# A change to a kernel

A Trainium2 kernel in raw Bass. Each change is traced through the code before it is run; then its result is given, and at the end why.

## The inputs

From the reference program:

~~~python
kernel_name = 'mk_prb_d2_jaxref_r8_b1c2cc'
~~~

The reference program's inputs, by name, type and shape:

~~~text
L0_attn_x: float32 [8, 256, 256]
L0_attn_W: float32 [256, 256]
L0_attn_lam_logit: float32 [4]
L0_attn_eta: float32 [4]
L0_attn_gamma: float32 [256]
L0_attn_beta: float32 [256]
L0_ffn_Wg: float32 [8, 256, 256]
L0_ffn_Wu: float32 [8, 256, 256]
L0_ffn_Wd: float32 [8, 256, 256]
L0_ffn_Ga: float32 [2, 256, 64]
L0_ffn_Gb: float32 [2, 64, 256]
L0_ffn_Ua: float32 [2, 256, 64]
L0_ffn_Ub: float32 [2, 64, 256]
L0_ffn_Da: float32 [2, 256, 64]
L0_ffn_Db: float32 [2, 64, 256]
L0_ffn_Wr: float32 [256, 8]
L0_ffn_temperature: float32 [1]
L1_attn_Wr: float32 [256, 256]
L1_attn_Wk: float32 [256, 256]
L1_attn_Wv: float32 [256, 256]
L1_attn_Wo: float32 [256, 256]
L1_attn_decay: float32 [256]
L1_attn_gn_weight: float32 [256]
L1_attn_gn_bias: float32 [256]
L1_ffn_gate_w: float32 [8, 256]
L1_ffn_expert_w: float32 [8, 256, 256]
L1_ffn_expert_b: float32 [8, 256]
~~~

## The kernel

This version passes the check below. Parts that the changes do not touch are left out, as marked.

~~~python
import math
from contextlib import ExitStack
import numpy as np
import concourse.bass as bass
from concourse import mybir
from concourse.alu_op_type import AluOpType as ALU
F32 = mybir.dt.float32
F32R = mybir.dt.float32r
I32 = mybir.dt.int32
U32 = mybir.dt.uint32
ACT = mybir.ActivationFunctionType
AX = mybir.AxisListType
P = 128
BATCH, TIME, D = 8, 256, 256
E = 8
# ... lines 16 to 18 left out
GB = 2
GT = GB * TIME
TILES = GT // P
GROUPS = BATCH // GB
LAST = GROUPS - 1
SCAN_AT = (5, 5, 5, 5)
NORM_AT = (4, 5, 5, 5)
REGION = LAST * GT
PIECES = 2 * LAST * GT // P + E - 1
SPARE = PIECES * P
UNITS = (PIECES + 1) // 2
UNIT_TILES = [range(2 * u, min(2 * u + 2, PIECES)) for u in range(UNITS)]
STAGES = 8
RINGS = 8
WIDE_UNITS = range(4, 9)
# ... lines 34 to 41 stand in the diff
LOWER = 0.5 - math.log(4.0 / 3.0)
LOWER_LOGIT = math.log(LOWER / (1.0 - LOWER))
ORDER = (2, 3, 4, 5, 6, 7, 0, 1)
NAMES = [f"gate{ORDER[0]}", f"up{ORDER[0]}"]
for _s in range(1, E):
    NAMES += [f"gate{ORDER[_s]}", f"up{ORDER[_s]}", f"down{ORDER[_s - 1]}"]
    if _s == SCAN_AT[0]:
        NAMES += ["mix"]
NAMES = NAMES[:-1] + ["r", "k", "v"] + NAMES[-1:] + [f"down{ORDER[E - 1]}", "o"] + [f"expert{_e}" for _e in range(E)]
WHERE = {name: n for n, name in enumerate(NAMES)}
MATS = len(NAMES)
WHOLE = slice(0, TILES)
# ... lines 54 to 59 left out
assert sorted(CHUNK_OF) == list(range(MATS))
# ... lines 61 to 69 left out
        self.eng, self.sem, self.count = eng, sem, 0
# ... lines 71 to 74 left out
def build(nc, x, weights, lora_gu, lora_down, small, bias, gamma_row, beta_row, sorted_rows, returned, part, out):
    ctx = ExitStack()
    with ctx:
        def sb(name, shape, dt=F32):
            return ctx.enter_context(nc.sbuf_tensor(name, shape, dt))
        def sem(name):
            return ctx.enter_context(nc.semaphore(name))
# ... lines 82 to 85 left out
        w_raw = nc.alloc_sbuf_tensor_at("w_raw", [P, MATS, KC * D], F32, offset=w_lo_at)
        routers = sb("routers", [P, 2, KC, 2, E], F32R)
        toep_hi = sb("toep_hi", [P, TIME], F32R)
        toep_lo = sb("toep_lo", [P, TIME], F32R)
        gamma = sb("gamma", [P, D])
        beta = sb("beta", [P, D])
        carry_gain = sb("carry_gain", [P, KC, TIME])
        small_in = sb("small_in", [P, SMALL])
        router_raw = small_in[:, 0:2 * KC * E].rearrange("p (n e) -> p n e", e=E)
        lam = small_in[:, 2 * KC * E:2 * KC * E + 2 * SCANS].rearrange("p (a k) -> p a k", a=2)
        temp = small_in[:, 2 * KC * E + 2 * SCANS:2 * KC * E + 2 * SCANS + 1]
        channel = small_in[:, SMALL - 3 * KC:SMALL].rearrange("p (n c) -> p n c", n=3)
        decay, norm_w, norm_b = channel[:, 0, :], channel[:, 1, :], channel[:, 2, :]
# ... lines 99 to 105 stand in the diff
        rows = [sb(f"rows{n}", [P, TILES, D]) for n in range(2)]
        ln = sb("ln", [P, TILES, D])
        xT_hi = sb("xT_hi", [P, KC, GT], F32R)
        xT_lo = sb("xT_lo", [P, KC, GT], F32R)
        y_at = nc.sbuf_base
        sb("y_area", [P, 2, KC, GT])
        yT_hi = nc.alloc_sbuf_tensor_at("yT_hi", [P, KC, GT], F32R, offset=y_at)
        yT_lo = nc.alloc_sbuf_tensor_at("yT_lo", [P, KC, GT], F32R, offset=y_at + KC * GT * 4)
        gu_factors = nc.alloc_sbuf_tensor_at("gu_factors", [P, 4, D], F32, offset=y_at)
        down_factors = nc.alloc_sbuf_tensor_at("down_factors", [RANK, 4, D], F32, offset=y_at + 4 * D * 4)
        scan_part = nc.alloc_sbuf_tensor_at("scan_part", [P, TILES, D], F32, offset=y_at)
        z_hi = yT_hi[:, :, :].rearrange("p k (b d) -> p k b d", b=GB)
        z_lo = yT_lo[:, :, :].rearrange("p k (b d) -> p k b d", b=GB)
        mid = sb("mid", [P, KC, GT])
        mid_hi = sb("mid_hi", [P, 2, KC, GT], F32R)
# ... lines 121 to 129 stand in the diff
        spot = gates_row[:, 112:112 + 2 * TILES * E].rearrange("p (t j e) -> p t j e", j=2, e=E)
        hot = sb("hot", [P, TILES, 2, E])
        slots = sb("slots", [P, LAST * TILES, 2], U32)
        slot_f = gates_row[:, 240:240 + 2 * TILES].rearrange("p (t j) -> p t j", j=2)
        base = sb("base", [P, E])
        row_gain = sb("row_gain", [P, TILES, 2])
        row_shift = sb("row_shift", [P, TILES, 2])
        def spent(name, cols):
            return w_raw[0:1, WHERE[name], cols]
        tile_id = spent("down2", slice(0, 32))
        passed = spent("down2", slice(32, 256)).rearrange("p (i e) -> p i e", e=E - 1)
        passed_tiles = spent("down2", slice(256, 480)).rearrange("p (i e) -> p i e", e=E - 1)
        filled = spent("down3", slice(0, E))
        ends = spent("down3", slice(E, 2 * E))
        ones = spent("down3", slice(2 * E, 3 * E))
        owner = spent("down3", slice(32, 64))
        start = spent("down3", slice(64, 96))
        owner_at = spent("down3", slice(128, 160)).bitcast(I32)
        rows_at = spent("down3", slice(160, 192)).bitcast(I32)
        to_row = w_raw[:, WHERE["down3"], 256:288].bitcast(U32)
        spare_row = w_raw[:, WHERE["down3"], 288:320]
        def over(label, tile_at, name, width, count=1):
            return nc.alloc_sbuf_tensor_at(label, [P, count * width], F32, offset=tile_at + WHERE[name] * KC * D * 4)
# ... lines 153 to 196 left out
        sums = sb("sums", [P, TILES])
# ... lines 198 to 206 left out
        G0, U0, G1, U1, D0, D1, M0, M1 = [
            ctx.enter_context(nc.psum_tensor(n, [P, 512], F32))
            for n in ("G0", "U0", "G1", "U1", "D0", "D1", "M0", "M1")]
        GU = [G0, U0, G1, U1]
        DN = [D0, D1]
        MT = [M0, M1]
        LORA_PS = [G1, U1, D0, D1, M0, M1]
        LORA_FACTORS = [(gu_factors, 0), (gu_factors, 0), (gu_factors, RANK), (gu_factors, RANK),
                        (down_factors, 0), (down_factors, 0)]
        chunk_loaded = [sem(f"chunk_loaded{n}") for n in range(len(CHUNKS))]
        lora_gu_loaded = [sem(f"lora_gu_loaded{e}") for e in range(2)]
        lora_down_loaded = sem("lora_down_loaded")
        small_loaded = sem("small_loaded")
        warm_made = sem("warm_made")
        table_loaded = sem("table_loaded")
        x_shift_ready = sem("x_shift_ready")
        xn_act_ready = sem("xn_act_ready")
        beta_loaded = sem("beta_loaded")
# ... lines 225 to 230 stand in the diff
        stored = sem("stored")
        const_made = sem("const_made")
        lam_tanh = sem("lam_tanh")
        decay_tanh = sem("decay_tanh")
        toep_made = sem("toep_made")
        picks_made = sem("picks_made")
        lora_ps = sem("lora_ps")
        lora_held = sem("lora_held")
        lora_added = sem("lora_added")
        high_ready = sem("high_ready")
        vector_low_ready = sem("vector_low_ready")
# ... lines 242 to 282 left out
        gatesT_ps = sem("gatesT_ps")
        gatesT_ready = sem("gatesT_ready")
# ... lines 285 to 292 left out
        att_lo_ready = sem("att_lo_ready")
        y_ps = sem("y_ps")
        y_added = sem("y_added")
        proj_ps = sem("proj_ps")
# ... lines 297 to 325 left out
        def at(g, per, n):
            return g * per + n
        def w_at(tile, name, k, cols=slice(0, D)):
            return tile[:, WHERE[name], k, cols]
        def load_x(eng, g, half):
            source = x[bass.ds(g * GT + half * 2 * P, 2 * P), :]
# ... lines 332 to 335 left out
        def half_cols(h):
            return slice(h * TIME, (h + 1) * TIME)
        def per_batch(a):
            return a.rearrange("p (b t) -> p b t", b=GB)
        def att_of(g):
            return att if g < LAST else att_late
        def att_hi_of(g):
            return yT_hi if g < LAST else mid_hi[:, 1, :, :]
        def att_lo_of(g):
            return yT_lo if g < LAST else mid_lo[:, 1, :, :]
        def late_banks(g):
            return MT if g < LAST else DN
        def proj_at(g, t):
            if g < LAST:
                return MT[t // 2][:, (t % 2) * D:(t % 2 + 1) * D]
            return (DN + MT)[t][:, 0:D]
        def unit_banks(u):
            if u < WIDE_UNITS.start:
                return MT
            return (GU[2 + u % 2] if u in WIDE_UNITS else MT[u % 2]), DN[(u + 1) % 2]
        def logitT(layer):
            return weighted[1][:, 2 * layer, 0:P]
        def logit_parts(bank):
            return bank[:, 0:P].rearrange("p (t c) -> p t c", t=TILES)[:, :, 0:2 * E]
        def logit0_bank(g):
            return D0 if g else M0
        def logit1_bank(g):
            return D1 if g < LAST else U0
        def unit_loads(u):
# ... lines 365 to 367 left out
        def side_by_side(rows_in, first):
            return rows_in[first:first + GT, :].rearrange("(p t) d -> p t d", t=TILES)
# ... lines 370 to 373 left out
        def _(sp):
            def load_chunk(c):
                first, end = CHUNKS[c]
                sp.dma_start(w_raw[:, first:end, :], weights[:, first:end, :]).then_inc(chunk_loaded[c], 16)
            def load_gu(e):
                rows = slice(e * RANK, (e + 1) * RANK)
                sp.dma_start(gu_factors[rows, :, :], lora_gu[rows, :, :]).then_inc(lora_gu_loaded[e], 16)
            load_x(sp, 0, 0)
            load_gu(0)
            load_gu(1)
            for c in range(6):
                load_chunk(c)
# ... lines 386 to 394 stand in the diff
            sp.wait_ge(xn_ready, 2)
            for half in range(2):
                load_x(sp, 1, half)
            sp.wait_ge(toep_made, 1)
            sp.dma_start(gamma[:, :], gamma_row[:, :].partition_broadcast(P)).then_inc(gamma_loaded, 16)
            sp.wait_ge(zero_made, 1)
# ... lines 401 to 406 stand in the diff
                    sp.dma_start(part[g * GT + t * P:g * GT + (t + 1) * P, :], rows[g % 2][:, t, :])\
                        .then_inc(part_stored, 16)
                sp.wait_ge(part_stored, at(g, 16 * TILES, 16 * TILES))
            for g in range(2):
                sp.wait_ge(att_lo_ready, at(g, KC, KC))
                for half in range(2):
                    source = x[(g + 2) * GT + half * 2 * P:(g + 2) * GT + (half + 1) * 2 * P, :]
                    sp.dma_start(ln[:, 2 * half:2 * half + 2, :], source.rearrange("(t p) d -> p t d", p=P))\
                        .then_inc(norm_x_loaded[half], 16)
                store_part(g)
                for half in range(2):
                    load_x(sp, g + 2, half)
            sp.wait_ge(table_ready, 1)
# ... lines 420 to 422 left out
            sp.wait_ge(scattered, at(LAST, 16 * 2 * TILES, 0))
            def load_unit(u):
                for i, n in enumerate(UNIT_TILES[u]):
                    sp.dma_start(stage[u % STAGES][:, i, :], sorted_rows[bass.ds(at_row[n], P), :])\
                        .then_inc(unit_loaded[u % STAGES], 16)
            for u in range(STAGES):
                sp.wait_ge(gu_ps, at(LAST, 4 * E, 8 if u < STAGES // 2 else 16))
                load_unit(u)
            def load_part(g):
                sp.dma_start(sums_of[g], side_by_side(part, g * GT)).then_inc(part_loaded[g], 16)
            sp.wait_ge(gu_ps, at(LAST, 4 * E, 24))
# ... lines 434 to 436 left out
            sp.wait_ge(gu_ps, at(LAST, 4 * E, 28))
            load_part(LAST - 1)
            for u in range(STAGES, UNITS):
                sp.wait_ge(unit_T_ps, u - STAGES + 1)
                sp.wait_ge(to_row_made, u - STAGES + 1)
                load_unit(u)
            for n in range(RINGS):
                sp.wait_ge(made_stored[n], stored_by(UNITS, n))
            for g in range(LAST):
                sp.dma_start(fetched[g], side_by_side(returned, SPARE + REGION + g * GT)).then_inc(fetched_rows[g], 16)
            for n in range(2 * LAST):
                g, pair = n // 2, slice(2 * (n % 2), 2 * (n % 2) + 2)
                sp.wait_ge(summed, n + 1)
                sp.dma_start(side_by_side(out, g * GT)[:, pair, :], sums_of[g][:, pair, :]).then_inc(stored, 16)
            sp.wait_ge(stored, 16 * (2 * LAST + TILES))
        @block.gpsimd
        def _(pool):
            nc.gpsimd.memset(ident[:, :], 0.0).then_inc(const_made, 1)
# ... lines 455 to 461 stand in the diff
            nc.gpsimd.affine_select(out=carry_gain[:, 0, :], in_=carry_gain[:, 0, :],
                                    compare_op=ALU.not_equal, fill=1.0, base=0, pattern=[[-1, TIME]],
                                    channel_multiplier=1).then_inc(const_made, 1)
            def add_beta(g):
                pool.wait_ge(xn_ready, at(g, 2, 2))
                pool.wait_ge(xn_act_ready, at(g, 2, 2))
                for half in range(2):
                    pool.wait_ge(x_loaded[half], at(g, 16, 16))
                for t in range(TILES):
                    last = nc.gpsimd.tensor_tensor(rows[g % 2][:, t, :], rows[g % 2][:, t, :], beta[:, :], ALU.add)
                last.then_inc(beta_added, 1)
            def split_low(first, end):
                for n in range(first, end):
                    pool.wait_ge(high_ready, n + 1)
                    flat = w_lo[:, n, :, :].rearrange("p k d -> p (k d)")
                    nc.gpsimd.tensor_tensor(flat, w_raw[:, n, :],
                                            w_hi[:, n, :, :].rearrange("p k d -> p (k d)").bitcast(F32),
                                            ALU.subtract).then_inc(pool_low_ready, 1)
# ... lines 480 to 485 left out
                nc.gpsimd.dma_start(w_raw[:, first:end, :], weights[:, first:end, :], accum_op=ALU.add)\
                    .then_inc(chunk_loaded[CHUNK_OF[first]], 16)
            pool.wait_ge(picks_made, 1)
            split_low(5, 7)
            pool.wait_ge(routed, 1)
            split_low(7, 14)
            pool.wait_ge(beta_loaded, 16)
            pool.wait_ge(down_added, at(0, 2 * E, 2 * FIRST_BETA))
            for t in range(TILES):
                ins = nc.gpsimd.tensor_tensor(rows[0][:, t, :], rows[0][:, t, :], beta[:, :], ALU.add)
            ins.then_inc(beta_added, 1)
# ... lines 497 to 519 stand in the diff
                        pool.wait_ge(down_added, at(g, 2 * E, 2 * (E - 2) + (t // 2 + 1 if g < LAST else 0)))
                    nc.gpsimd.tensor_tensor(rows[g % 2][:, t, :], rows[g % 2][:, t, :], scan_part[:, t, :], ALU.add)\
                        .then_inc(scan_added, 1)
            def att_low(g):
                for c in range(KC):
                    pool.wait_ge(att_hi_ready, at(g, KC, c + 1))
                    nc.gpsimd.tensor_tensor(per_batch(att_lo_of(g)[:, c, :]), att_of(g)[:, c, :, :],
                                            per_batch(att_hi_of(g)[:, c, :]).bitcast(F32), ALU.subtract)\
                        .then_inc(att_lo_ready, 1)
            steps = Chain(pool, chosen_step)
            def count_chosen(g):
                pool.wait_ge(gap_ready, g + 1)
# ... lines 532 to 538 left out
            def number_tokens(g):
                pool.wait_ge(cleared, 16 * (E + 1))
                pool.wait_ge(scattered, at(g, 16 * 2 * TILES, 0))
                for j in range(2):
                    nc.gpsimd.iota(weighted[j][:, :, D], pattern=[[P, TILES]], base=SPARE + j * REGION + g * GT,
                                   channel_multiplier=1, allow_small_or_imprecise_dtypes=True)\
# ... lines 545 to 562 left out
            def join(g):
                pool.wait_ge(part_loaded[g], 16)
                nc.gpsimd.dma_start(sums_of[g], side_by_side(returned, SPARE + g * GT), accum_op=ALU.add)\
                    .then_inc(joined[g], 16)
            def add_fetched(n):
                g, pair = n // 2, slice(2 * (n % 2), 2 * (n % 2) + 2)
# ... lines 569 to 572 left out
            for g in range(GROUPS):
                if g == LAST:
                    pool.wait_ge(down_ps, at(LAST, 2 * E, 4))
                    nc.gpsimd.iota(spare_row, pattern=[[P, 32]], base=0, channel_multiplier=1,
# ... lines 577 to 582 left out
                if g < LAST:
                    count_chosen(g)
                    number_tokens(g)
                    if g == LAST - 1:
                        pool.wait_ge(down_ps, at(LAST, 2 * E, 2))
                        nc.gpsimd.iota(tile_id, pattern=[[1, 32]], base=0, channel_multiplier=0,
# ... lines 589 to 605 left out
        def _(pe):
# ... lines 607 to 620 left out
            def lora(i):
                src, row = LORA_FACTORS[i]
                a, b = src[row:row + RANK, 2 * (i % 2), :], src[row:row + RANK, 2 * (i % 2) + 1, :]
# ... lines 624 to 627 left out
            def transpose_x(g):
                for k in range(KC):
                    for t in range(TILES):
# ... lines 631 to 635 left out
                        ins = nc.tensor.transpose(MT[k][:, t * P:(t + 1) * P], ln[:, t, k * P:(k + 1) * P],
                                                  ident[:, :])
                    ins.then_inc(xT_ps, 1)
            def router_start(bank, layer, hi, lo, done):
                for n, (part, k) in enumerate([(part, k) for part in (hi, lo) for k in range(KC)]):
                    if layer and part is lo and k == 0:
                        pe.wait_ge(yT_lo_ready, done[1] * KC)
                    ins = nc.tensor.matmul(bank[0:2 * E, :], routers[:, layer, k, :, :].rearrange("p a e -> p (a e)"),
                                           part[:, k, :], start=n == 0, stop=n == 2 * KC - 1)
                ins.then_inc(done[0], 1)
            def router_end(bank, layer, g):
                pe.wait_ge(logitT_copied[layer], g + 1)
                nc.tensor.transpose(bank[:, 0:P], logitT(layer), ident[:, :])\
                    .then_inc(logit1_ps if layer else logit0_ps, 1)
            def scan_input(g):
                need("mix")
                for b in range(GB):
                    for half in range(2):
                        cols = slice((2 * b + half) * P, (2 * b + half + 1) * P)
                        ins = passes(MT[b][:, half * D:(half + 1) * D],
                                     [(xT_hi[:, k, cols], xT_lo[:, k, cols], w_at(w_hi, "mix", k),
# ... lines 657 to 665 left out
            def first_product(up):
                n = WHERE[NAMES[up]]
                cols = slice(0, P)
                for k in range(KC):
                    pe.wait_ge(high_ready, n + 1)
                    pe.wait_ge(xT_hi_ready, k + 1)
                    nc.tensor.matmul(GU[up][:, :], w_hi[:, n, k, cols], xT_hi[:, k, :], start=k == 0, stop=False)
                for k in range(KC):
                    pe.wait_ge(vector_low_ready, n + 1)
                    nc.tensor.matmul(GU[up][:, :], w_lo[:, n, k, cols], xT_hi[:, k, :], start=False, stop=False)
                for k in range(KC):
                    pe.wait_ge(xT_lo_ready, k + 1)
                    ins = nc.tensor.matmul(GU[up][:, :], w_hi[:, n, k, cols], xT_lo[:, k, :], start=False,
                                           stop=k == KC - 1)
                ins.then_inc(gu_ps, 1)
            def gate_up(g, e, chunks=range(KC), between=None):
                for q in [2 * c + up for c in chunks for up in range(2)]:
# ... lines 683 to 692 left out
                    passes(GU[q][:, :], [(w_at(w_hi, name, k, slice(c * P, (c + 1) * P)),
                                          w_at(w_lo, name, k, slice(c * P, (c + 1) * P)),
                                          xT_hi[:, k, :], xT_lo[:, k, :]) for k in range(KC)])\
                        .then_inc(gu_ps, 1)
            def down(g, e):
                need(f"down{ORDER[e]}")
                pe.wait_ge(mid_lo_ready, at(g, 2 * E, 2 * e + 2))
                for t in range(TILES):
# ... lines 701 to 704 left out
                    cols = slice(t * P, (t + 1) * P)
                    ins = passes(DN[t // 2][:, (t % 2) * D:(t % 2 + 1) * D],
                                 [(mid_hi[:, e % 2, k, cols], mid_lo[:, e % 2, k, cols],
# ... lines 708 to 710 left out
            def project_rkv_half(g, h):
                cols = half_cols(h)
                for name, bank in (("r", GU[2 * h]), ("k", GU[2 * h + 1]), ("v", DN[h])):
                    if name == "v":
                        pe.wait_ge(unit_evicted, WIDE_UNITS.stop - 1 + h)
                    for c in range(KC):
                        ins = passes(bank[:, half_cols(c)], [(w_at(w_hi, name, k, slice(c * P, (c + 1) * P)),
                                                              w_at(w_lo, name, k, slice(c * P, (c + 1) * P)),
                                                              yT_hi[:, k, cols], yT_lo[:, k, cols])
                                                             for k in range(KC)])
                    ins.then_inc(rkv_ps, 1)
            def transpose_y(g):
                for t in range(TILES):
                    pe.wait_ge(yn_ready, at(g, TILES, t + 1))
                    for k in range(KC):
                        ins = nc.tensor.transpose(MT[k][:, t * P:(t + 1) * P], ln[:, t, k * P:(k + 1) * P],
                                                  ident[:, :])
                        if t == TILES - 1:
                            ins.then_inc(yT_ps, 1)
            def logits(g):
# ... lines 731 to 737 stand in the diff
                nc.tensor.matmul(seen, ahead, chosen.rearrange("p t e -> p (t e)"), start=False, stop=True)\
                    .then_inc(rank_ps, 1)
            def unit_transpose(u):
                bank = unit_banks(u)[0]
                pe.wait_ge(unit_loaded[u % STAGES],
                           unit_loads(u))
                if u:
                    pe.wait_ge(unit_lo_ready, u if u < WIDE_UNITS.start else u - 1)
                for i in range(len(UNIT_TILES[u])):
                    for k in range(KC):
                        ins = nc.tensor.transpose(bank[:, (2 * k + i) * P:(2 * k + i + 1) * P],
                                                  stage[u % STAGES][:, i, k * P:(k + 1) * P], ident[:, :])
# ... lines 750 to 764 left out
            def project_rkv(g, c, tiles=WHOLE):
                cols = slice(tiles.start * P, tiles.stop * P)
                pe.wait_ge(silu_ready, at(g + 1, 2 * E, c + 1))
                pe.wait_ge(mid_ready, at(g + 1, 2 * E, c + 1))
                for name, bank in (("r", GU[2 * c]), ("k", GU[2 * c + 1]), ("v", DN[c])):
# ... lines 770 to 777 left out
                    passes(bank[:, cols], [(w_at(w_hi, name, k, slice(c * P, (c + 1) * P)),
                                            w_at(w_lo, name, k, slice(c * P, (c + 1) * P)),
                                            yT_hi[:, k, cols], yT_lo[:, k, cols]) for k in range(KC)])\
                        .then_inc(rkv_ps, 1)
            def expert_pair(g, job):
# ... lines 783 to 786 left out
                bank = (GU + MT)[job % 6]
# ... lines 788 to 793 left out
                cols = slice(t * P, (t + 1) * P)
                first = WHERE[f"expert{2 * pair}"]
                passes(bank[:, :].rearrange("p (e d) -> p e d", e=2),
                       [(yT_hi[:, k, cols], yT_lo[:, k, cols],
                         w_hi[:, first:first + 2, k, :], w_lo[:, first:first + 2, k, :]) for k in range(KC)])\
                    .then_inc(y_ps, 1)
            def moments(g, step):
                pe.wait_ge(moments_ready, at(g, 2, step + 1))
                bank = late_banks(g)[1]
                src = mv_g[:, :, 0] if step == 0 else spread_g[:, :]
                nc.tensor.matmul(bank[:, 4 * step:4 * step + GB], mean_w, src, start=True, stop=True)\
                    .then_inc(moments_ps, 1)
            def transpose_gates(g):
# ... lines 807 to 816 stand in the diff
                pe.wait_ge(gatesT_ready, at(g, 1, 1))
                pe.wait_ge(att_lo_ready, at(g, KC, KC))
                for t in range(TILES):
                    cols = slice(t * P, (t + 1) * P)
# ... lines 821 to 827 stand in the diff
            pe.wait_ge(warm_made, 1)
            for _ in range(WARMUPS):
                nc.tensor.matmul(M0[:, :], xT_lo[:, 0, 0:P], xT_lo[:, 0, :], start=True, stop=True)
            for i in range(LORA_HELD):
                if i % 2 == 0:
                    pe.wait_ge(lora_gu_loaded[i // 2], 16)
                lora(i)
            pe.wait_ge(const_made, 5)
            transpose_x(0)
            first_product(0)
            pe.wait_ge(routers_ready, 1)
            router_start(M0, 0, xT_hi, xT_lo, (logitT_ps[0], 1))
# ... lines 840 to 954 left out
        def _(act):
            def copy(o, i):
                return nc.scalar.activation(o, i, ACT.Copy)
            load_x(act, 0, 1)
            act.dma_start(small_in[:, :], small[:, :]).then_inc(small_loaded, 16)
            def high(n):
# ... lines 961 to 964 left out
                copy(w_hi[:, n, :, :].rearrange("p k d -> p (k d)"), w_raw[:, n, :]).then_inc(high_ready, 1)
            def hold_lora(i):
                act.wait_ge(lora_ps, i + 1)
                copy(w_raw[:, WHERE[LORA_NAMES[i]], :], LORA_PS[i][:, :]).then_inc(lora_held, 1)
            def x_high(g):
                for k in range(KC):
                    act.wait_ge(xT_ps, at(g, KC, k + 1))
                    copy(xT_hi[:, k, :], MT[k][:, :]).then_inc(xT_hi_ready, 1)
            def z_high(g):
                for b in range(GB):
                    act.wait_ge(z_ps, at(g, GB, b + 1))
                    copy(z_hi[:, :, b, :], halves_of(MT[b])).then_inc(z_hi_ready, 1)
# ... lines 977 to 981 left out
            def mid_high(g, e, c):
                act.wait_ge(mid_ready, at(g, 2 * E, 2 * e + c + 1))
                copy(mid_hi[:, e % 2, c, :], mid[:, c, :]).then_inc(mid_hi_ready, 1)
            def logits_out(g, layer):
# ... lines 986 to 990 left out
                for t in range(TILES):
                    ins = copy(logitT(layer)[32 * t:32 * t + 2 * E, :], bank[0:2 * E, t * P:(t + 1) * P])
# ... lines 993 to 1002 left out
            def scan_norm(g):
                act.wait_ge(scan_stats_ready, at(g, 1, 1))
                for t in range(TILES):
                    nc.scalar.activation(scan_part[:, t, :], MT[t % 2][:, (t // 2) * D:(t // 2 + 1) * D],
                                         ACT.Identity, scale=rstd_h[:, t:t + 1], bias=shift_h[:, t:t + 1])\
                        .then_inc(scan_normed, 1)
            def x_norm(g):
                act.wait_ge(x_shift_ready, at(g, 1, 1))
                for t in (2, 3):
                    nc.scalar.activation(ln[:, t, :], norm_source(g)[:, t, :], ACT.Identity, scale=rstd0[:, t:t + 1],
                                         bias=shift0[:, t:t + 1]).then_inc(xn_act_ready, 1)
# ... lines 1014 to 1047 left out
            def tanh_gap(g):
                act.wait_ge(gap_ready, at(g, 1, 1))
                nc.scalar.activation(th1[:, :], gap[:, :], ACT.Tanh, scale=0.5).then_inc(th1_ready, 1)
            def weigh(g, tiles):
                act.wait_ge(row_gain_ready, g + 1)
                act.wait_ge(cleared, 16 * (E + 1))
                act.wait_ge(scattered, at(g, 16 * 2 * TILES, 0))
                for t in tiles:
                    for j in range(2):
                        nc.scalar.activation(weighted[j][:, t, 0:D], rows[g % 2][:, t, :], ACT.Identity,
                                             scale=row_gain[:, t, j:j + 1], bias=row_shift[:, t, j:j + 1])\
# ... lines 1059 to 1065 stand in the diff
                    nc.scalar.activation(att_of(g)[:, c, b, :], att_of(g)[:, c, b, :], ACT.Identity,
                                         scale=gain_g[:, c, b:b + 1], bias=shift_g[:, c, b:b + 1])\
                        .then_inc(normed, 1)
            def att_high(g, c):
                act.wait_ge(normed, at(g, 4, GB * (c + 1)))
                copy(per_batch(att_hi_of(g)[:, c, :]), att_of(g)[:, c, :, :]).then_inc(att_hi_ready, 1)
            def unit_high(u):
                act.wait_ge(unit_T_ps, u + 1)
                if u >= 2:
                    act.wait_ge(unit_ps, u - 1)
                n = len(UNIT_TILES[u])
                copy(pieceT_hi[u % 2][:, :, 0:n, :],
                     unit_banks(u)[0][:, :].rearrange("p (k i s) -> p k i s", k=KC, i=2)[:, :, 0:n, :])\
                    .then_inc(unit_hi_ready, 1)
            def unit_out(u):
# ... lines 1081 to 1084 left out
                copy(made[u % RINGS][:, 0:n, :], unit_banks(u)[1][:, 0:n * D].rearrange("p (i d) -> p i d", i=n))\
# ... lines 1086 to 1090 left out
            def group(g, nxt):
# ... lines 1092 to 1127 left out
                def y_high():
                    for k in range(KC):
                        act.wait_ge(yT_ps, at(g, KC, k + 1))
                        copy(yT_hi[:, k, :], MT[k][:, :]).then_inc(yT_hi_ready, 1)
# ... lines 1132 to 1145 left out
                else:
# ... lines 1147 to 1167 left out
                    for t in range(TILES):
                        act.wait_ge(result_ready, at(g, TILES, t + 1))
                        act.dma_start(out[g * GT + t * P:g * GT + (t + 1) * P, :], rows[g % 2][:, t, :])\
# ... lines 1171 to 1174 left out
        def _(dve):
# ... lines 1176 to 1204 left out
            def low(o, i, hi):
                return v.tensor_tensor(o, i, hi.bitcast(F32), ALU.subtract)
# ... lines 1207 to 1215 left out
            def x_norm(g, last_stats):
# ... lines 1217 to 1221 left out
                for t in range(2):
                    v.tensor_scalar(ln[:, t, :], norm_source(g)[:, t, :], mv0[:, t, 0:1], rstd0[:, t:t + 1],
                                    ALU.subtract, ALU.mult).then_inc(xn_ready, 1)
            def x_low(g):
                for k in range(KC):
                    dve.wait_ge(xT_hi_ready, at(g, KC, k + 1))
                    low(xT_lo[:, k, :], MT[k][:, :], xT_hi[:, k, :]).then_inc(xT_lo_ready, 1)
            def z_low(g):
                for b in range(GB):
                    dve.wait_ge(z_hi_ready, at(g, GB, b + 1))
                    low(z_lo[:, :, b, :], halves_of(MT[b]), z_hi[:, :, b, :]).then_inc(z_lo_ready, 1)
            def scan_stats(g):
                dve.wait_ge(h_ps, at(g, 2, 2))
                norm_stats(scan, [MT[t % 2][:, (t // 2) * D:(t // 2 + 1) * D] for t in range(TILES)],
# ... lines 1236 to 1281 left out
            def route_end(g):
                front(v.tensor_tensor(zone[:, :, :], picked[:, :, 0, :], picked[:, :, 1, :], ALU.add))
                front(v.tensor_tensor(fall, fall, zone[:, :, :], ALU.mult))
                def norm(row):
                    front(v.tensor_reduce(sums[:, :], row, AX.X, ALU.add))
# ... lines 1287 to 1354 left out
            def y_out(g):
                for t in range(TILES):
                    v.tensor_scalar(ln[:, t, :], rows[g % 2][:, t, :], mv1[:, t, 0:1], rstd1[:, t:t + 1],
                                    ALU.subtract, ALU.mult).then_inc(yn_ready, 1)
            def y_low(g):
                for k in range(KC):
                    dve.wait_ge(yT_hi_ready, at(g, KC, k + 1))
                    low(yT_lo[:, k, :], MT[k][:, :], yT_hi[:, k, :]).then_inc(yT_lo_ready, 1)
            def gates_start(g):
# ... lines 1364 to 1370 left out
                v.tensor_tensor(gap[:, :], top_v[:, :, 0], top_v[:, :, 1], ALU.subtract).then_inc(gap_ready, 1)
# ... lines 1372 to 1383 left out
            def find_places(g):
                dve.wait_ge(rank_ps, g + 1)
                seen = M0[:, 0:(TILES + 1) * E].rearrange("p (t e) -> p t e", e=E)
                back(v.scalar_tensor_tensor(place[:, :, :], seen[:, 0:TILES, :], float(P),
                                            base[:, :].unsqueeze(1).broadcast_to([P, TILES, E]), ALU.mult, ALU.add))
                v.scalar_tensor_tensor(base[:, :], seen[:, TILES, :], float(P), base[:, :], ALU.mult, ALU.add)\
# ... lines 1390 to 1394 left out
            def make_table():
# ... lines 1396 to 1399 left out
                setup(v.scalar_tensor_tensor(filled, only, -float(REGION), base[0:1, :], ALU.mult, ALU.add))
# ... lines 1401 to 1410 left out
                setup(v.tensor_tensor(start, tile_id, start, ALU.subtract))
# ... lines 1412 to 1418 left out
                if u >= 2:
                    dve.wait_ge(unit_ps, u - 1)
                low(pieceT_lo[u % 2][:, :, 0:n, :],
                    unit_banks(u)[0][:, :].rearrange("p (k i s) -> p k i s", k=KC, i=2)[:, :, 0:n, :],
                    pieceT_hi[u % 2][:, :, 0:n, :]).then_inc(unit_lo_ready, 1)
                find_returns(u)
            def find_returns(u):
                tiles = UNIT_TILES[u]
                dve.wait_ge(ids_made, 2)
                dve.wait_ge(unit_loaded[u % STAGES], unit_loads(u))
                v.tensor_tensor(to_row[:, tiles.start:tiles.stop], stage[u % STAGES][:, 0:len(tiles), D],
# ... lines 1430 to 1437 stand in the diff
                    .then_inc(gates_ready, 1)
            def attention_start(g, c):
                dve.wait_ge(rkv_ps, at(g, 6, 3 * c + 2))
                v.tensor_tensor(att[:, c, :, :], GU[2 * c + 1][:, :].rearrange("p (b t) -> p b t", b=GB),
                                carry_gain[:, c, :].unsqueeze(1).broadcast_to([P, GB, TIME]), ALU.mult)\
                    .then_inc(k_used, 1)
                dve.wait_ge(rkv_ps, at(g, 6, 3 * c + 3))
                dve.wait_ge(k_used, at(g, KC, c + 1))
                v.tensor_tensor(att[:, c, :, :], att[:, c, :, :],
                                DN[c][:, :].rearrange("p (b t) -> p b t", b=GB), ALU.mult).then_inc(v_used, 1)
            def attention_end(g, c):
# ... lines 1449 to 1466 left out
            def moments_middle(g):
                dve.wait_ge(moments_ps, at(g, 2, 1))
                back(v.tensor_copy(mean_g[:, :], late_banks(g)[1][:, 0:GB]))
                back(v.tensor_tensor(spread_g[:, :], mv_g[:, :, 0], mean_g[:, :], ALU.subtract))
# ... lines 1471 to 1473 left out
            def moments_end(g):
                dve.wait_ge(moments_ps, at(g, 2, 2))
                rsqrt(back, rstd_g[:, :], late_banks(g)[1][:, 4:4 + GB], 4 * GN_EPS, GB)
# ... lines 1477 to 1480 left out
                v.tensor_tensor(shift_g[:, :, :], norm_b.unsqueeze(2).broadcast_to([P, KC, GB]),
                                shift_g[:, :, :], ALU.subtract).then_inc(gain_ready, 1)
            def pair_add(g, job):
                pair, t = job // TILES, job % TILES
                dve.wait_ge(y_ps, job + 1)
                for i in range(2):
                    if i:
                        back(ins)
                    ins = v.scalar_tensor_tensor(rows[g % 2][:, t, :], (GU + MT)[job % 6][:, i * D:(i + 1) * D],
                                                 gates[:, t, 2 * pair + i:2 * pair + i + 1], rows[g % 2][:, t, :],
                                                 ALU.mult, ALU.add)
                ins.then_inc(y_added, 1)
            def result(g):
                if g < LAST:
                    dve.wait_ge(weighted_ready, at(g, 2 * TILES, 2 * TILES))
                else:
                    dve.wait_ge(y_added, JOBS)
                for t in range(TILES):
                    if g == LAST or t % 2 == 0:
                        dve.wait_ge(proj_ps, at(g, TILES, t + 1 if g == LAST else t + 2))
                    v.tensor_tensor(rows[g % 2][:, t, :], rows[g % 2][:, t, :], proj_at(g, t), ALU.add)\
                        .then_inc(result_ready, 1)
            def make_scan_matrix(scans):
                if 0 in scans:
                    dve.wait_ge(lam_tanh, 1)
                    dve.wait_ge(const_made, 5)
                    setup(v.tensor_scalar(lam[:, 0, :], lam[:, 0, :], 0.5, 0.5, ALU.mult, ALU.add))
                unit, run = carry_gain[:, 0, :], carry_gain[:, 1, :]
                for k in scans:
                    setup(v.tensor_tensor_scan(run, lam[:, 0, k:k + 1].broadcast_to([P, TIME]), unit, 0.0,
                                               ALU.mult, ALU.add))
                    setup(v.scalar_tensor_tensor(gamma[:, :], run, lam[:, 1, k:k + 1],
                                                 gamma[:, :] if k else unit, ALU.mult, ALU.add))
                if SCANS - 1 in scans:
# ... lines 1515 to 1527 left out
            def split_routers():
                dve.wait_ge(small_loaded, 16)
                setup(v.reciprocal(inv_temp[:, :], temp))
                hi, lo = [routers[:, :, :, part, :].rearrange("p n k e -> p (n k) e") for part in range(2)]
# ... lines 1532 to 1546 left out
            setup(v.tensor_scalar(base[:, :], expert_id[:, :], float(REGION), None, ALU.mult))
# ... lines 1548 to 1675 left out
def kernel(L0_attn_x, L0_attn_W, L0_attn_lam_logit, L0_attn_eta, L0_attn_gamma, L0_attn_beta, L0_ffn_Wg,
           L0_ffn_Wu, L0_ffn_Wd, L0_ffn_Ga, L0_ffn_Gb, L0_ffn_Ua, L0_ffn_Ub, L0_ffn_Da, L0_ffn_Db, L0_ffn_Wr,
           L0_ffn_temperature, L1_attn_Wr, L1_attn_Wk, L1_attn_Wv, L1_attn_Wo, L1_attn_decay,
           L1_attn_gn_weight, L1_attn_gn_bias, L1_ffn_gate_w, L1_ffn_expert_w, L1_ffn_expert_b):
    import concourse.bacc as bacc
    from concourse.bass_utils import run_bass_kernel_spmd
    a = np.asarray
# ... lines 1683 to 1687 left out
    weights = np.ascontiguousarray(
        np.stack([mats[n] for n in NAMES]).reshape(MATS, KC, P, D).transpose(2, 0, 1, 3).reshape(P, MATS, KC * D))
    def factors(pairs):
        return np.stack([m for first, second in pairs for m in (a(first).T, a(second))], axis=1)
    lora_gu = np.concatenate([factors([(a(L0_ffn_Ga)[e], a(L0_ffn_Gb)[e]), (a(L0_ffn_Ua)[e], a(L0_ffn_Ub)[e])])
                              for e in range(2)], axis=0)
    lora_down = factors([(a(L0_ffn_Da)[e], a(L0_ffn_Db)[e]) for e in range(2)])
    router = np.stack([a(L0_ffn_Wr).reshape(KC, P, E), a(L1_ffn_gate_w).T.reshape(KC, P, E)]).transpose(2, 0, 1, 3)
    channel = np.stack([a(L1_attn_decay), a(L1_attn_gn_weight), a(L1_attn_gn_bias)]).reshape(3, KC, P)\
        .transpose(2, 0, 1)
    rows = np.concatenate([a(L0_attn_lam_logit).reshape(-1), a(L0_attn_eta).reshape(-1),
                           a(L0_ffn_temperature).reshape(-1)])
    small = np.concatenate([router.reshape(P, -1), np.broadcast_to(rows, (P, rows.size)), channel.reshape(P, -1)],
                           axis=1)
    arrays = {
        "x": a(L0_attn_x).reshape(BATCH * TIME, D),
        "weights": weights,
# ... lines 1705 to 1711 stand in the diff
    arrays = {k: np.ascontiguousarray(v) for k, v in arrays.items()}
    nc = bacc.Bacc("TRN2", target_bir_lowering=False, num_devices=1, dynamic_dma_scratch_size=4096)
    args = [nc.dram_tensor(k, v.shape, mybir.dt.from_np(v.dtype), kind="ExternalInput").ap()
            for k, v in arrays.items()]
    out = nc.dram_tensor("out", (BATCH * TIME, D), F32, kind="ExternalOutput").ap()
    sorted_rows = nc.dram_tensor("sorted_rows", (E * REGION + P, D + 1), F32).ap()
    returned = nc.dram_tensor("returned", (SPARE + 2 * REGION, D), F32).ap()
    part = nc.dram_tensor("part", (REGION, D), F32).ap()
    build(nc, *args, sorted_rows, returned, part, out)
    r = run_bass_kernel_spmd(nc, [arrays], core_ids=[0])
    return r.results[0]["out"].reshape(BATCH, TIME, D)
~~~

## The check

Each version is built for the chip and then run in the instruction-level simulator with its race detector on. The run must end, and the outputs must be finite and agree with the reference within bounds. A version can fail by a data race, a semaphore race, a deadlock, NaN or inf, wrong values, a read of memory that it has not written, or a refusal by the build. The simulator fills memory that was never written with NaN and refuses most reads of bytes that still belong to an earlier tile. The race detector takes semaphore waits and drains, with what follows from them, as order. Queue order serves between TensorE's matmuls and transposes, except in the row-tile case below; on another engine it does not order a compute instruction's write after an earlier compute instruction's read, whatever the distance. It also counts as data races, when nothing orders them, two engines on one PSUM bank and 32-partition quadrant, reads included; two matmuls from different row tiles of one tiling mode into one bank and quadrant; and two Pool instructions in which different Q7 cores both read or both write the same 16 partitions, the cores being counted from each operand's start partition. A wait on an engine's compute instruction covers its earlier compute instructions. Most reads of SBUF or PSUM bytes last written under another tensor's name are refused, padding included.

## Change 1, to the kernel above

~~~diff
--- before.py
+++ after.py
@@ -34,8 +34,9 @@
 SCANS = 4
 PAIRS = E // 2
 JOBS = PAIRS * TILES
-BIAS_ROWS = (0, 32, 64)
-BIAS_K = 96
+BIAS_PARTS = 3
+BIAS_K = 32
+assert BIAS_K * TILES == P
 LN_EPS = 1e-5
 GN_EPS = 1e-5
 CENTER = 1.0 / math.e
@@ -99,7 +100,7 @@
         inv_temp = sb("inv_temp", [P, 1])
         ident = sb("ident", [P, P])
         expert_id = sb("expert_id", [P, E])
-        bias_w = sb("bias_w", [BIAS_K, D], F32R)
+        bias_w = sb("bias_w", [P, D], F32R)
         bias_raw = sb("bias_raw", [P, D])
         mean_w = bias_raw[:, 0:P]
         ahead = bias_raw[:, P:2 * P]
@@ -121,9 +122,9 @@
         mid_lo = sb("mid_lo", [P, 2, KC, GT], F32R)
         r_at = nc.sbuf_base
         r_half = sb("r_half", [P, GT])
-        gatesT = nc.alloc_sbuf_tensor_at("gatesT", [BIAS_K, GT], F32R, offset=r_at)
-        gates_row = sb("gates_row", [P, TILES * BIAS_K])
-        gates_wide = gates_row[:, :].rearrange("p (t c) -> p t c", t=TILES)
+        gatesT = nc.alloc_sbuf_tensor_at("gatesT", [P, P], F32R, offset=r_at)
+        gates_row = sb("gates_row", [P, 248])
+        gates_wide = gates_row[:, 0:P]
         chosen = gates_row[:, 0:(TILES + 1) * E].rearrange("p (t e) -> p t e", e=E)
         chosen_ahead = gates_row[:, 40:40 + (TILES + 1) * E].rearrange("p (t e) -> p t e", e=E)
         place = gates_row[:, 80:80 + TILES * E].rearrange("p (t e) -> p t e", e=E)
@@ -225,6 +226,7 @@
         gamma_loaded = sem("gamma_loaded")
         bias_loaded = sem("bias_loaded")
         bias_made = sem("bias_made")
+        bias_placed = sem("bias_placed")
         routers_ready = sem("routers_ready")
         routed = sem("routed")
         x_loaded = [sem(f"x_loaded{h}") for h in range(2)]
@@ -386,9 +388,7 @@
             sp.dma_start(beta[:, :], beta_row[:, :].partition_broadcast(P)).then_inc(beta_loaded, 16)
             load_chunk(6)
             sp.dma_start(down_factors[:, :, :], lora_down[:, :, :]).then_inc(lora_down_loaded, 16)
-            sp.wait_ge(bias_made, 1)
-            for row in BIAS_ROWS:
-                sp.dma_start(bias_raw[row:row + E, :], bias[:, :]).then_inc(bias_loaded, 16)
+            sp.dma_start(bias_raw[:, :], bias[:, :]).then_inc(bias_loaded, 16)
             for c in range(7, len(CHUNKS)):
                 if CHUNKS[c] not in JOINED:
                     load_chunk(c)
@@ -401,6 +401,10 @@
             for e in range(E + 1):
                 empty = sorted_rows[e * REGION:min((e + 1) * REGION, E * REGION + P), :].rearrange("(n p) d -> p n d", p=P)
                 sp.dma_start(empty, weighted[0][:, 0:1, :].broadcast_to([P, empty.shape[1], D + 1])).then_inc(cleared, 16)
+            sp.wait_ge(bias_made, 2)
+            for t in range(TILES):
+                rows_lo = slice(t * BIAS_K + E, t * BIAS_K + 2 * E)
+                sp.dma_start(bias_w[rows_lo, :].bitcast(F32), bias_raw[rows_lo, :]).then_inc(bias_placed, 16)
             def store_part(g):
                 for t in range(TILES):
                     sp.wait_ge(result_ready, at(g, TILES, t + 1))
@@ -455,7 +459,6 @@
             nc.gpsimd.iota(expert_id[:, :], pattern=[[1, E]], base=0, channel_multiplier=0,
                            allow_small_or_imprecise_dtypes=True).then_inc(const_made, 1)
             nc.gpsimd.memset(carry_gain[:, 0, :], 0.0).then_inc(const_made, 1)
-            nc.gpsimd.memset(bias_raw[:, :], 0.0).then_inc(bias_made, 1)
             pool.wait_ge(const_made, 3)
             nc.gpsimd.affine_select(out=ident[:, :], in_=ident[:, :], compare_op=ALU.not_equal, fill=1.0,
                                     base=0, pattern=[[-1, P]], channel_multiplier=1).then_inc(const_made, 1)
@@ -497,23 +500,25 @@
             split_low(14, 17)
             pool.wait_ge(xn_ready, at(1, 2, 2))
             split_low(17, WHERE["o"])
-            pool.wait_ge(bias_loaded, 16 * 3)
-            nc.gpsimd.tensor_copy(bias_w[:, :], bias_raw[0:BIAS_K, :]).then_inc(bias_made, 1)
-            pool.wait_ge(bias_made, 2)
-            row = BIAS_ROWS[1]
-            nc.gpsimd.tensor_tensor(bias_w[row:row + E, :], bias_raw[row:row + E, :],
-                                    bias_w[row:row + E, :].bitcast(F32), ALU.subtract).then_inc(bias_made, 1)
-            pool.wait_ge(bias_made, 3)
-            nc.gpsimd.memset(bias_raw[:, :], 1.0 / P).then_inc(bias_made, 1)
-            pool.wait_ge(bias_made, 4)
-            nc.gpsimd.affine_select(out=ahead, in_=ahead, compare_op=ALU.is_gt, fill=0.0, base=0, pattern=[[1, P]],
-                                    channel_multiplier=-1).then_inc(bias_made, 1)
+            pool.wait_ge(bias_loaded, 16)
+            nc.gpsimd.tensor_copy(bias_w[:, :], bias_raw[:, :]).then_inc(bias_made, 1)
+            pool.wait_ge(bias_made, 1)
+            nc.gpsimd.tensor_tensor(bias_raw[:, :].bitcast(F32R), bias_raw[:, :], bias_w[:, :].bitcast(F32),
+                                    ALU.subtract).then_inc(bias_made, 1)
+            def make_means():
+                pool.wait_ge(bias_placed, 16 * TILES)
+                nc.gpsimd.memset(bias_raw[:, :], 1.0 / P).then_inc(bias_made, 1)
+                pool.wait_ge(bias_made, 3)
+                nc.gpsimd.affine_select(out=ahead, in_=ahead, compare_op=ALU.is_gt, fill=0.0, base=0, pattern=[[1, P]],
+                                        channel_multiplier=-1).then_inc(bias_made, 1)
             def scan_add(g):
                 pool.wait_ge(gamma_loaded, 16)
                 for t in range(TILES):
                     pool.wait_ge(scan_normed, at(g, TILES, t + 1))
                     nc.gpsimd.tensor_tensor(scan_part[:, t, :], scan_part[:, t, :], gamma[:, :], ALU.mult)\
                         .then_inc(scan_scaled, 1)
+                if g == 0:
+                    make_means()
                 for t in range(TILES):
                     pool.wait_ge(scan_scaled, at(g, TILES, t + 1))
                     if t % 2 == 0:
@@ -731,7 +736,7 @@
                 pe.wait_ge(yT_hi_ready, at(g, KC, KC))
                 router_start(logit1_bank(g), 1, yT_hi, yT_lo, (logitT_ps[1], g + 1))
             def rank(g):
-                pe.wait_ge(bias_made, 5)
+                pe.wait_ge(bias_made, 4)
                 pe.wait_ge(chosen_step, at(g, TILES + 1, TILES + 1))
                 seen = M0[:, 0:(TILES + 1) * E]
                 nc.tensor.matmul(seen, mean_w, chosen_ahead.rearrange("p t e -> p (t e)"), start=True, stop=False)
@@ -807,10 +812,7 @@
                 pe.wait_ge(gates_ready, at(g, 1, 1))
                 if g < LAST:
                     pe.wait_ge(place_ready, g + 1)
-                for t in range(TILES):
-                    ins = nc.tensor.transpose(late_banks(g)[0][0:BIAS_K, t * P:(t + 1) * P], gates_wide[:, t, :],
-                                              ident[:, :])
-                ins.then_inc(gatesT_ps, 1)
+                nc.tensor.transpose(late_banks(g)[0][:, 0:P], gates_wide, ident[:, :]).then_inc(gatesT_ps, 1)
             def project_o(g):
                 need("o")
                 pe.wait_ge(gain_ready, at(g, 1, 1))
@@ -821,7 +823,8 @@
                     o = proj_at(g, t)
                     if g == LAST and t >= 2:
                         pe.wait_ge(y_added, JOBS - 7 + t)
-                    nc.tensor.matmul(o, gatesT[:, cols], bias_w[:, :], start=True, stop=False)
+                    part = slice(t * BIAS_K, (t + 1) * BIAS_K)
+                    nc.tensor.matmul(o, gatesT[part, :], bias_w[part, :], start=True, stop=False)
                     ins = passes(o, [(att_hi_of(g)[:, k, cols], att_lo_of(g)[:, k, cols], w_at(w_hi, "o", k),
                                       w_at(w_lo, "o", k)) for k in range(KC)], first=False)
                     ins.then_inc(proj_ps, 1)
@@ -1059,7 +1062,7 @@
                             .then_inc(weighted_ready, 1)
             def gates_out(g):
                 act.wait_ge(gatesT_ps, at(g, 1, 1))
-                copy(gatesT[:, :], late_banks(g)[0][0:BIAS_K, :]).then_inc(gatesT_ready, 1)
+                copy(gatesT[:, :], late_banks(g)[0][:, 0:P]).then_inc(gatesT_ready, 1)
             def att_norm(g, c):
                 act.wait_ge(gain_ready, at(g, 1, 1))
                 for b in range(GB):
@@ -1430,8 +1433,8 @@
                                 spare_row[:, tiles.start:tiles.stop], ALU.max).then_inc(to_row_made, 1)
             def spread_gates(g):
                 back(v.memset(gates_wide, 0.0))
-                parts = gates_wide.rearrange("p t (n c) -> p t n c", n=len(BIAS_ROWS))[:, :, :, 0:E]
-                for n in range(3):
+                parts = gates_wide.rearrange("p (t n c) -> p t n c", t=TILES, c=E)
+                for n in range(BIAS_PARTS):
                     ins = v.tensor_copy(parts[:, :, n, :].bitcast(F32R), gates[:, :, :])
                 back(ins)
                 low(parts[:, :, 2, :].bitcast(F32R), gates[:, :, :], parts[:, :, 2, :].bitcast(F32R))\
@@ -1705,7 +1708,8 @@
         "lora_gu": lora_gu,
         "lora_down": lora_down,
         "small": small,
-        "bias": a(L1_ffn_expert_b),
+        "bias": np.tile(np.concatenate([a(L1_ffn_expert_b)] * BIAS_PARTS
+                                       + [np.zeros((BIAS_K - BIAS_PARTS * E, D), np.float32)]), (TILES, 1)),
         "gamma_row": a(L0_attn_gamma).reshape(1, D),
         "beta_row": a(L0_attn_beta).reshape(1, D),
     }
~~~

### Trace

**1. The diff, hunk by hunk.**
- Constants: `BIAS_ROWS` and `BIAS_K = 96` become `BIAS_PARTS = 3`, `BIAS_K = 32`, with an assert 32*4 == 128.
- `bias_w` goes from 96 to 128 partitions.
- `gatesT` becomes [128, 128], `gates_row` [128, 248] and `gates_wide` its columns 0:128.
- A semaphore `bias_placed` is added.
- SP: one full-height load of `bias_raw` without a wait; later four 8-row DMAs from `bias_raw` to `bias_w`.
- Pool: the first memset of `bias_raw` goes. The low part is formed in place over `bias_raw`. The mean and `ahead` constants move into `make_means`, inside `scan_add(0)`.
- PE: `rank` waits for `bias_made` 4, one gate transpose replaces four, and the bias matmul takes a 32-partition slice.
- ACT copies [128, 128] to `gatesT`.
- DVE `spread_gates` gets a new view.
- Host: `bias` becomes 128 rows.

**2. Host layout.** `a(L1_ffn_expert_b)` is [8, 256]. Three copies plus 32-24 = 8 zero rows give 32 rows, and tiling by 4 gives [128, 256]. `bias_raw[:, :]` is [128, 256], so shapes agree. Every partition is written by this DMA, so the removed memset leaves no unwritten row.

**3. Splitting the bias.** Pool waits `bias_loaded` 16, which is one DMA. `tensor_copy(bias_w, bias_raw)` raises `bias_made` to 1. After the wait for 1, the subtract writes `bias_raw = bias_raw - bias_w` and raises it to 2. Does the in-place write race with the copy's read? The wait for 1 orders it. All operands start at partition 0 in SBUF, so each Q7 core stays on its own 16 partitions.

**4. Placing the low rows.** SP waits `bias_made` 2, which follows both Pool writes. t=0 copies rows 8:16, t=1 rows 40:48, t=3 rows 104:112. The source is float32 and the destination is bitcast to float32, so there is no cast, and the issuing queue may be SP. The low part was already produced as F32R, so the bytes are rounded. Whether a builder check traces F32R producers through such a DMA is something the Trainium skill does not say. Four DMAs give 64 on `bias_placed`, and the only wait is for 64, the full sum, so no partial value is consumed. This respects the skill's warning in "DMA: Bandwidth & Descriptors" about DMAs sharing one semaphore.

**5. Overwriting `bias_raw`.** `make_means` waits 64 before `memset(bias_raw, 1/P)`, so the four DMA reads are finished. The memset gives 3, the wait for 3 follows, and `affine_select` gives 4. Total 4, matching `pe.wait_ge(bias_made, 4)`. With `g == 0` guarding it, it runs once.

**6. Does PE see the constants and `bias_w`?** `rank` waits for 4, which follows Pool's wait for 64 and so the DMA writes. Could `moments` or `project_o` precede any such wait? Their inputs come after `scan_added` of group 0, incremented by Pool instructions after `affine_select`; a wait on those covers earlier Pool work. Also `att_lo_ready`, awaited in `project_o`, comes from Pool later still. Closed.

**7. Can the new SP/Pool exchange deadlock?** SP now stops on `bias_made` 2 after the `cleared` loop. Its next old wait is `att_lo_ready` of group 0, which Pool increments after `scan_add(0)`, later than `bias_made` 2. So everything SP issues after this point already needed Pool past it. In the other direction, Pool in `scan_add(0)` needs SP past `xn_ready` 2, `toep_made` and `zero_made`. Pool already waits `gamma_loaded`, issued by SP after `toep_made`. Only `zero_made` is new in front of Pool. Its producer is left out, so a dependence of it on group 0's `scan_added` cannot be excluded or shown. The nine clearing DMAs need not finish, since SP does not wait on `cleared` there.

**8. Gate columns.** `gates_wide.rearrange("p (t n c) -> p t n c", t=4, c=8)` gives n = 4. Column 32t+8n+e: n=0 and n=1 hold the rounded gates, n=2 first the rounded gates, then `gates` minus them, and n=3 stays zero from the memset. `back` separates the memset from the copies and the last copy from `low`. Against bias rows: n=0 is high*high, n=1 high gate*low bias, n=2 low gate*high bias, n=3 zero*zero. These are the same three products as before.

**9. `gates_row` aliases.** `chosen` is 0:40, `chosen_ahead` 40:80, `place` 80:112, `spot` 112:176, `slot_f` 240:248. The last ends exactly at 248. The new memset covers 0:128, a subset of the old 384 columns, so no new overlap arises. SBUF shrinks by 136*4 = 544 bytes.

**10. Transpose and copy.** Input [128, 128], output M0 (or D0 in the last group) columns 0:128 on all partitions. Quadrant 3 is newly touched. Does it meet a DVE read of M0 by `find_places`? `pe.wait_ge(place_ready, g + 1)` closes that. ACT copies after `gatesT_ps`, and PE waits `gatesT_ready` before overwriting M0.

**11. `gatesT` over `r_half`.** It occupies 512 of 2048 bytes per partition, now on 32 more partitions. `r_half` uses all 128 partitions, so the waits that protected 0:96 order whole instructions and protect the rest too. Reads of `gatesT[part, :]` lie in the freshly copied [128, 128].

**12. The bias matmul.** For t=0 it reads partitions 0:32, for t=3 partitions 96:128. lhsT is [32, 128], rhs [32, 256], output [128, 256], so K matches. "TensorE: Matmul & The Clock Gate" allows start partitions 0/32/64/96 for row tiles. The row index 32t+8n+e, column p, holds token p of tile t, so selecting by rows replaces the old `cols`.

**13. Row tiles in one bank.** For g < LAST, t=0 and t=1 both write M0, with halves 0:256 and 256:512, from row tiles 0 and 32. t=2 and t=3 do the same in M1 from rows 64 and 96. Is this the forbidden pair? Between the two bias matmuls stand the `passes` of t=0 with K = 128 over `k`, in the full-array mode and into the same bank. Bias t=0 and those are of different tiling modes, as are those and bias t=1. The check's rule names pairs of one mode, so queue order holds on both links and chains t=0 before t=1. A detector that refused that chain would report B. In the last group the banks are D0, D1, M0, M1, all distinct.

**14. Accumulation bits.** Bias t=1 with `start=True` clears M0's bits over all quadrants, but the t=0 group has already issued its last product. t=0's data stays, as the PSUM page states that only bits are cleared.

**15. Weighing.** Values, shapes, counts and aliases all come out consistent. The riskiest new access is the row-tiled bias matmul sharing M0 and M1 between two row tiles. It is closed by the full-array `passes(o, ...)` between them. Smaller doubts are the unseen producer of `zero_made` and the F32 DMA into an F32R operand. The forecast is a pass, with a PSUM race the likeliest failure.

Verdict before the run: it passes the check (chance of passing: 71 in 100).

### Result

The version failed with a data race.

~~~text
PsumBankConflict: PSUM bank conflict (core 0): PE WRITE(M0) and the earlier PE WRITE(M0) both use PSUM bank 6, partitions 0-31, and nothing orders them: the earlier instruction is PE instruction #759 and engine PE is only synchronized with PE instructions through #734. PSUM collision: two Tensor Engine matmuls from different row tiles (stationary operands at SBUF partitions 0 and 32, tiling mode 32x128) write the same PSUM bank quadrant (partitions 0-127 and 0-127) without ordering. The PE array runs different row tiles of one tiling mode concurrently; on trn2 this is NRT error 1004 (PSUM_COLLISION) at 4 or more fp32 columns per matmul and silently wrong sums at 1-2 columns.
Prior Instruction I-1919 :  PE Matmult wait:S[att_lo_ready]>=2 out=[dt.float32@M0_set:[[512, 128], [1, 256]]] in=[dt.float32r@bias_w_set:[[256, 32], [1, 256]], dt.float32r@gatesT_55_set:[[128, 32], [1, 128]]] start_tensor_calc=True stop_tensor_calc=False tile_size=(32, 128) tile_position=(0, 0) 
Current Instruction I-1926 :  PE Matmult out=[dt.float32@M0_set+256:[[512, 128], [1, 256]]] in=[dt.float32r@bias_w_set+8192:[[256, 32], [1, 256]], dt.float32r@gatesT_55_set+4096:[[128, 32], [1, 128]]] start_tensor_calc=True stop_tensor_calc=False tile_size=(32, 128) tile_position=(32, 0) 
~~~

## Trying a fix

The message pairs I-1919, the bias matmul of g = 0, t = 0 (`att_lo_ready` >= 2, `tile_position=(0, 0)`, M0 columns from 0), with I-1926, that of t = 1 (`tile_position=(32, 0)`, M0+256). Both run in mode 32x128. PE is synchronized through #734 only, and the earlier one is #759. The six instruction numbers between are the `passes` products; their full-array mode orders nothing here, contrary to step 13. The changed line `nc.tensor.matmul(o, gatesT[part, :], bias_w[part, :], ...)` moved the row tile with `t`, while `proj_at` keeps two tiles per bank. A completion wait repairs this pair. `proj_ps` already counts each tile's last product, which covers the earlier bias matmul, so odd `t` waits for g*4 + t. This also mends t = 2 and 3 in M1. The last group uses four banks.

~~~diff
--- before.py
+++ after.py
@@ -824,4 +824,6 @@
                     if g == LAST and t >= 2:
                         pe.wait_ge(y_added, JOBS - 7 + t)
+                    if g < LAST and t % 2:
+                        pe.wait_ge(proj_ps, at(g, TILES, t))
                     part = slice(t * BIAS_K, (t + 1) * BIAS_K)
                     nc.tensor.matmul(o, gatesT[part, :], bias_w[part, :], start=True, stop=False)
~~~

At t = 1 and t = 3 the threshold is g*4 + t, exactly the increments issued by then, so the wait needs only earlier PE work and cannot deadlock. It orders both the first bias matmul and the full-array products before the next row tile. No space or semaphore is added, and other counts stay. The remaining risk is a second fault behind the first, such as reuse of these banks from another row tile, or wrong values from the new layout. Chance of passing: 88 in 100.

The patched version passed the check.

The run confirms that a wait on `proj_ps` before odd `t`, for g < LAST, clears the conflict in M0. The M1 pair was never reported; the same line orders it. The program was not run on a chip. The patch cures the fault and keeps the change whole. For g < LAST, odd `t` now waits for all of tile t - 1, its full-array products included.

## Why change 1 failed

The rule comes from the check: queue order serves between TensorE instructions except across row tiles, so two matmuls from different row tiles of one tiling mode that write one bank and quadrant need a synchronisation, whatever stands between them. Before the change, `gatesT[:, cols]` and `bias_w[:, :]` always started at partition 0, so every bias matmul used the same row tile and queue order was enough.

Whether this pair collides on a chip is not shown. The Trainium skill's PSUM page demands software synchronisation between row tiles that access one bank, and gives error 1004 as measured for two such writes into one bank and quadrant. The order in which matmuls start and end does not by itself keep two row tiles from running at once. Here six full-array products stand between the two, and no run shows whether they still overlap.

The trace in hindsight. Step 13 went wrong. It found the exact pair, then closed it with "queue order holds on both links and chains t=0 before t=1". That chaining through matmuls of another tiling mode was assumed. The check excepts row tiles from queue order and does not require the two matmuls to be adjacent. The step even wrote that a detector refusing the chain would report B.

The printed code showed no `pe.wait_ge` on a completion between t=0 and t=1 when g < LAST; `pe.wait_ge(y_added, JOBS - 7 + t)` covers only LAST. Step 15 repeated the error by calling the intervening `passes(o, ...)` the closing line. Step 12 was right that the tile positions are legal, but legality gives no order. The doubts over `zero_made` and the F32R DMA did not come up: the patched version keeps those lines and passed.

To carry over. When a change slices a matmul's contraction rows so that its start partition varies, list every pair of row tiles of one tiling mode that write one PSUM bank and quadrant, and require a semaphore wait or a drain that orders them; full-array matmuls in between do not count as order for this check.
